# A change to a kernel

A Trainium2 kernel in raw Bass. Each change is traced through the code before it is run; then its result is given, and at the end why.

## The inputs

The reference program's inputs, by name, type and shape:

~~~text
L0_attn_hidden_states: float32 [8, 2048, 256]
L0_attn_in_proj_w: float32 [1024, 256]
L0_attn_conv1d_w: float32 [512, 4]
L0_attn_conv1d_b: float32 [512]
L0_attn_x_proj_w: float32 [48, 512]
L0_attn_dt_proj_w: float32 [512, 16]
L0_attn_dt_proj_b: float32 [512]
L0_attn_A_log: float32 [512, 16]
L0_attn_D_param: float32 [512]
L0_attn_out_proj_w: float32 [256, 512]
L0_ffn_gate_w: float32 [8, 256]
L0_ffn_ln_w: float32 [256]
L0_ffn_ln_b: float32 [256]
L0_ffn_fc1s: float32 [8, 1024, 256]
L0_ffn_b1s: float32 [8, 1024]
L0_ffn_fc2s: float32 [8, 256, 1024]
L0_ffn_b2s: float32 [8, 256]
~~~

## The kernel

This version passes the check below. Parts that the changes do not touch are left out, as marked.

~~~python
from contextlib import ExitStack
import concourse.bass as bass
from concourse import mybir
F32 = mybir.dt.float32
BF16 = mybir.dt.bfloat16
I32 = mybir.dt.int32
ALU = mybir.AluOpType
ACT = mybir.ActivationFunctionType
AX = mybir.AxisListType
P = 128
CH = 512
NB = CH // P
LN_EPS = 1e-5
class Alloc:
    def __init__(self, nc, ctx):
        self.nc, self.ctx = nc, ctx
    def sb(self, name, shape, dt=F32):
        return self.ctx.enter_context(self.nc.sbuf_tensor(name, shape, dt))
    def ps(self, name, shape, dt=F32):
        return self.ctx.enter_context(self.nc.psum_tensor(name, shape, dt))
    def sem(self, name):
        return self.ctx.enter_context(self.nc.semaphore(name))
STEPS = [(0, "X", 0), (0, "X", 1), (1, "X", 2), (1, "X", 3), (2, "Y", 0), (2, "C", 0),
         (3, "Y", 1), (3, "C", 1), (4, "Y", 2), (4, "C", 2), (5, "Y", 3), (5, "C", 3), (6, "T", 0), (6, "T", 1),
         (7, "XP", 0), (8, "CT", 0), (8, "D", 0), (9, "D", 1), (9, "D", 2), (10, "D", 3), (10, "L", 0),
         (11, "Z", 0), (11, "Z", 1), (12, "Z", 2), (12, "Z", 3), (13, "O", 0), (14, "O", 1)]
SPARE = 2
DA_RING, HT_RING = 4, 4
GROUP = {"X": "front", "C": "front", "XP": "front", "CT": "front", "D": "front", "Z": "front",
         "Y": "post1", "O": "post1", "T": "post2", "L": "post2"}
BANK = {(kind, i): n % SPARE for n, (_, kind, i) in enumerate(STEPS)}
ORDER = {g: [(k, i) for _, k, i in STEPS if GROUP[k] == g] for g in ("front", "post1", "post2")}
N_FRONT, N_POST1 = len(ORDER["front"]), len(ORDER["post1"])
LAG = {"front": -1, "post1": 1, "post2": 2}
DU = [("delta", 0), ("delta", 1), ("du", 0), ("delta", 2), ("du", 1), ("delta", 3), ("du", 2), ("du", 3)]
DU_AT = {14: (0, 1, 2, 3), 15: (4, 5, 6, 7)}
GATE_AT = 5
SILU_AT, SILU_Z_AT, SOFTPLUS_AT, DOUBLE_AT, ROUTER_EXP_AT = 7, 1, 12, 5, 13
NORM_AT, ROUTER_AT, ROUTER_END_AT, STATS_AT = 3, 11, 14, 15
def steps_of(groups):
    return [(slot, kind, i) for slot, kind, i in STEPS if GROUP[kind] in groups]
def last_use(m, ring):
    return next(k for k in range(1, 64) if (m - k) % 64 % ring == m % ring)
def nth(kind, i):
    return ORDER[GROUP[kind]].index((kind, i)) + 1
def stage1(nc, d, n_chunks, per_batch):
    DT, NS = 4, 16
    FR, P1, P2 = "front", "post1", "post2"
    BS = 4
    SM = 5
    assert per_batch % 4 == 0
    with ExitStack() as ctx:
        a = Alloc(nc, ctx)
        ident = a.sb("ident", [P, P])
        win = a.sb("win", [P, 2, 1024])
        wconv = a.sb("wconv", [P, DT, 4])
        conv = a.sb("conv", [P, DT, 4, P])
        wx = a.sb("wx", [P, DT, 48])
        wdt = a.sb("wdt", [16, 512])
        wo = a.sb("wo", [P, DT, 256])
        gate = a.sb("gate", [P, 2, 8])
        vecs = a.sb("vecs", [P, 3, DT])
        negA = a.sb("negA", [P, DT, NS])
        half = a.sb("half", [P, NB])
        keep_h = a.sb("keep_h", [P, 1], I32)
        keep_x = a.sb("keep_x", [P, 1], I32)
        xin = a.sb("xin", [P, 2, CH])
        xh = a.sb("xh", [P, DT, 3 + CH])
        u = [a.sb(f"u{i}", [P, DT, CH]) for i in range(2)]
        dl = [a.sb(f"dl{i}", [P, DT, CH]) for i in range(2)]
        du = [a.sb(f"du{i}", [P, DT, CH]) for i in range(2)]
        sz = [a.sb(f"sz{i}", [P, DT, CH]) for i in range(2)]
        xdbl = a.sb("xdbl", [48, CH])
        ct = [a.sb(f"ct{i}", [P, NB, NS]) for i in range(2)]
        bb = [a.sb(f"bb{i}", [P, BS, CH]) for i in range(2)]
        dbu = [a.sb(f"dbu{i}", [P, DT, CH]) for i in range(2)]
        h = [a.sb(f"h{i}", [P, DT, CH]) for i in range(2)]
        hlast = a.sb("hlast", [P, NS, DT])
        carry = a.sb("carry", [P, NS, DT])
        acc = [a.sb(f"acc{i}", [P, NB, 512]) for i in range(2)]
        g = a.sb("g", [P, DT, CH])
        xres = a.sb("xres", [P, NB, 256])
        stats = a.sb("stats", [P, NB, 6])
        mv = a.sb("mv", [P, NB, 2])
        ve = a.sb("ve", [P, NB])
        rstd = a.sb("rstd", [P, NB])
        shift = a.sb("shift", [P, NB])
        x2 = a.sb("x2", [P, NB, 256])
        x1t = x2[:].rearrange("p (i b) f -> p i (b f)", i=2)
        lg = a.sb("lg", [P, NB, 8])
        mx = a.sb("mx", [P, NB])
        ssum = a.sb("ssum", [P, NB])
        da = [(a.ps if i < 2 else a.sb)(f"da{i}", [P, CH]) for i in range(DA_RING)]
        ht = [a.ps(f"ht{i}", [P, 512]) for i in range(HT_RING)]
        spare = [a.ps(f"spare{i}", [P, 512]) for i in range(SPARE)]
        S = a.sem
        te_passed, dve_passed, sp_passed = S("te_passed"), S("dve_passed"), S("sp_passed")
        loaded, ident_ok = S("weights_loaded"), S("ident_ready")
        set_ok, negA_ok, conv_ok = S("constants_set"), S("negA_ready"), S("conv_ready")
        exp_done, dbu_done, scan_done, tr_done, mac_done = (
            S("exp_done"), S("dbu_done"), S("scan_done"), S("turned"), S("mac_done"))
        last_saved, carry_ok, halo_ok = S("last_saved"), S("carry_ready"), S("halo_ready")
        keep_h_ok, keep_x_ok = S("keep_h_toggled"), S("keep_x_toggled")
        pe = {FR: S("pe_front"), P1: S("pe_post1"), P2: S("pe_post2")}
        out_of = {FR: S("front_evacuated"), P1: S("post1_evacuated"), P2: S("post2_evacuated")}
        silu_u, silu_z, soft = S("silu_u"), S("silu_z"), S("softplus_steps")
        du_ok, gated, var_ok, rstd_ok = S("du_steps"), S("gated"), S("variance_ready"), S("rstd_ready")
        stats_ok, normed, doubled = S("stats_steps"), S("x1_ready"), S("x1_doubled")
        shift_ok = S("shift_ready")
        exp_l, sm = S("router_exp"), S("router_steps")
        xin_in, xres_in, b_out, b_in = (
            S("xin_in"), S("xres_in"), S("b_out"), [S(f"b_in{i}") for i in range(2)])
        x1_out, x2_out = S("x1_out"), S("x2_out")
        def step_done(kind, i, c):
            grp = GROUP[kind]
            k = c - LAG[grp]
            if kind == "L":
                return sm, k * SM + 2
            per = {FR: N_FRONT, P1: N_POST1, P2: 2}[grp]
            return out_of[grp], k * per + nth(kind, i)
        def pe_done(kind, i, c):
            grp = GROUP[kind]
            return pe[grp], (c - LAG[grp]) * len(ORDER[grp]) + nth(kind, i)
        with nc.Block() as block:
            @block.sync
            def _(sp):
                for dst, src in ((win, d["win"]), (wconv, d["wconv"]), (wx, d["wx"]), (wdt, d["wdt"]),
                                 (wo, d["wo"]), (gate, d["gate"]), (vecs, d["vecs"]), (negA, d["alog"])):
                    sp.dma_start(dst[:], src).then_inc(loaded, 16)
                def load_xin(f):
                    sp.dma_start(xin[:], d["xt"][:, bass.ds(f * CH, CH)].rearrange("(k p) t -> p k t", p=P)
                                 ).then_inc(xin_in, 16)
                def b_write(f, q):
                    s, v = step_done("XP", 0, f - 1)
                    sp.wait_ge(s, v)
                    sp.dma_start(d["b_rows"][q], xdbl[16:32, :]).then_inc(b_out, 16)
                def b_read(f, q, part):
                    if part == 0:
                        sp.wait_ge(b_out, 16 * f + 16)
                        sp.sem_inc(sp_passed, 1)
                    if not (isinstance(f, int) and f == 0 and part < 2):
                        sp.wait_ge(dbu_done, f * NS + (part - 1) * BS)
                    sp.dma_start(bb[part % 2][:], d["b_rows"][q, BS * part:BS * part + BS, :].partition_broadcast(P)
                                 ).then_inc(b_in[part % 2], 16)
                def chunk(c, q, groups, more, scan=True):
                    if scan:
                        b_read(c, q, 2)
                    if P2 in groups:
                        sp.wait_ge(normed, c - 1)
                        sp.dma_start(rows(d["x1s"], c - 2)[:, :, 0:256], xres[:]).then_inc(x1_out, 16)
                        sp.wait_ge(doubled, c - 1)
                        sp.dma_start(rows(d["acc"], c - 2), x2[:]).then_inc(x2_out, 16)
                    if P1 in groups:
                        if P2 in groups:
                            s, v = pe_done("T", 1, c)
                            sp.wait_ge(s, v)
                            sp.sem_inc(sp_passed, 1)
                            sp.wait_ge(x1_out, 16 * (c - 1))
                        sp.dma_start(xres[:], rows(d["x"], c - 1)).then_inc(xres_in, 16)
                    if scan:
                        b_read(c, q, 3)
                    if FR in groups:
                        b_write(c + 1, 1 - q)
                        b_read(c + 1, 1 - q, 0)
                        if more:
                            s, v = pe_done("Z", 3, c)
                            sp.wait_ge(s, v)
                            load_xin(c + 2)
                        b_read(c + 1, 1 - q, 1)
                def rows(t, c):
                    return t[bass.ds(c * CH, CH), :].rearrange("(b p) f -> p b f", p=P)
                load_xin(0)
                b_write(0, 0)
                b_read(0, 0, 0)
                b_read(0, 0, 1)
                s, v = pe_done("Z", 3, -1)
                sp.wait_ge(s, v)
                load_xin(1)
                chunk(0, 0, (FR,), True)
                chunk(1, 1, (FR, P1), True)
                with sp.Fori(1, n_chunks // 2 - 1) as j:
                    chunk(2 * j, 0, (FR, P1, P2), True)
                    chunk(2 * j + 1, 1, (FR, P1, P2), True)
                chunk(n_chunks - 2, 0, (FR, P1, P2), False)
                chunk(n_chunks - 1, 1, (P1, P2), False)
                chunk(n_chunks, 0, (P1, P2), False, False)
                chunk(n_chunks + 1, 1, (P2,), False, False)
                sp.wait_ge(x1_out, 16 * n_chunks)
                sp.wait_ge(x2_out, 16 * n_chunks)
            @block.gpsimd
            def _(pool):
                pool.memset(ident[:], 0.0).then_inc(ident_ok, 1)
                pool.memset(half[:], -0.5).then_inc(set_ok, 1)
                pool.memset(keep_h[:], -1).then_inc(keep_h_ok, 1)
                pool.memset(keep_x[:], -1).then_inc(keep_x_ok, 1)
                pool.wait_ge(ident_ok, 1)
                pool.affine_select(out=ident[:], in_=ident[:], compare_op=ALU.not_equal, fill=1.0, base=0,
                                   pattern=[[-1, P]], channel_multiplier=1).then_inc(ident_ok, 1)
                def delta_u(f, q, pieces):
                    for k in pieces:
                        what, dt = DU[k]
                        if k == 0:
                            pool.wait_ge(soft, 2 * f + 2)
                        if what == "delta":
                            pool.tensor_tensor(dl[q][:, dt, :], dl[q][:, dt, :], du[q][:, dt, :],
                                               ALU.add).then_inc(du_ok, 1)
                        else:
                            pool.wait_ge(du_ok, f * len(DU) + DU.index(("delta", dt)) + 1)
                            pool.tensor_tensor(du[q][:, dt, :], dl[q][:, dt, :], u[q][:, dt, :],
                                               ALU.mult).then_inc(du_ok, 1)
                def gating(c, q, i):
                    s, v = step_done("Y", i, c)
                    pool.wait_ge(s, v)
                    if i == 0:
                        pool.wait_ge(silu_z, c)
                    pool.tensor_tensor(g[:, i, :], g[:, i, :], sz[q][:, i, :], ALU.mult).then_inc(gated, 1)
                def chunk(c, q, groups, scan=True):
                    for n in range(NS if scan else 1):
                        if scan:
                            if n == 0:
                                pool.wait_ge(du_ok, (c + 1) * len(DU))
                            part, m = divmod(n, BS)
                            if m == 0:
                                pool.wait_ge(b_in[part % 2], 16 * (c * (NS // BS // 2) + part // 2) + 16)
                            if not (isinstance(c, int) and c == 0 and n < 2):
                                pool.wait_ge(scan_done, (c * NS + n - 1) * DT)
                            pool.tensor_tensor(dbu[n % 2][:], du[q][:],
                                               bb[part % 2][:, m:m + 1, :].to_broadcast([P, DT, CH]),
                                               ALU.mult).then_inc(dbu_done, 1)
                        if P2 in groups and n == (1 if scan else 0):
                            pool.wait_ge(var_ok, c - 1)
                            pool.tensor_tensor(rstd[:], ve[:], half[:], ALU.pow).then_inc(rstd_ok, 1)
                        if P1 in groups:
                            for i in range(DT):
                                if n == GATE_AT + i or not scan:
                                    gating(c, 1 - q, i)
                        if FR in groups and n in DU_AT:
                            delta_u(c + 1, 1 - q, DU_AT[n])
                chunk(0, 0, (FR,))
                chunk(1, 1, (FR, P1))
                with pool.Fori(1, n_chunks // 2 - 1) as j:
                    chunk(2 * j, 0, (FR, P1, P2))
                    chunk(2 * j + 1, 1, (FR, P1, P2))
                chunk(n_chunks - 2, 0, (FR, P1, P2))
                chunk(n_chunks - 1, 1, (P1, P2))
                chunk(n_chunks, 0, (P1, P2), False)
                chunk(n_chunks + 1, 1, (P2,), False)
            @block.scalar
            def _(act):
                act.wait_ge(loaded, 16 * 8)
                act.activation(negA[:], negA[:], ACT.Exp).then_inc(negA_ok, 1)
                act.wait_ge(negA_ok, 1)
                act.mul(negA[:], negA[:], -1.0).then_inc(negA_ok, 1)
                act.wait_ge(negA_ok, 2)
                def exps(c, q, n):
                    for dt in range(DT):
                        e = (c * NS + n) * DT + dt
                        if n == 0:
                            act.wait_ge(du_ok, c * len(DU) + DU.index(("delta", dt)) + 1)
                        m = n * DT + dt
                        if not (isinstance(c, int) and c == 0 and m < DA_RING):
                            act.wait_ge(scan_done, e - last_use(m, DA_RING) + 1)
                        act.activation(da[m % DA_RING][:], dl[q][:, dt, :], ACT.Exp,
                                       scale=negA[:, dt, n:n + 1]).then_inc(exp_done, 1)
                def save_last(c, n):
                    act.wait_ge(scan_done, (c * NS + n + 1) * DT)
                    act.copy(hlast[:, n, :], h[n % 2][:, :, CH - 1]).then_inc(last_saved, 1)
                def evacuate(kind, i, c, q):
                    bank = spare[BANK[kind, i]]
                    s, v = pe_done(kind, i, c)
                    act.wait_ge(s, v)
                    done = out_of[GROUP[kind]]
                    f = c + 1
                    if kind == "X":
                        if i == 0:
                            act.wait_ge(halo_ok, f + 1)
                        act.copy(xh[:, i, 3:], bank[:]).then_inc(done, 1)
                    elif kind == "C":
                        if not (isinstance(c, int) and c < 1):
                            s, v = step_done("Y", i, c)
                            act.wait_ge(s, v)
                        act.activation(u[q][:, i, :], bank[:], ACT.Identity,
                                       bias=vecs[:, 0, i:i + 1]).then_inc(done, 1)
                    elif kind == "Z":
                        if i == 0 and not (isinstance(c, int) and c < 1):
                            act.wait_ge(gated, DT * c)
                        act.copy(sz[q][:, i, :], bank[:]).then_inc(done, 1)
                    elif kind == "XP":
                        if not (isinstance(f, int) and f == 0):
                            act.wait_ge(b_out, 16 * f)
                        act.copy(xdbl[:], bank[0:48, :]).then_inc(done, 1)
                    elif kind == "CT":
                        act.copy(ct[q][:], bank[:, 0:NB * 48].rearrange("p (b r) -> p b r", b=NB)[:, :, 32:48]
                                 ).then_inc(done, 1)
                    elif kind == "D":
                        if not (isinstance(f, int) and f < 2):
                            act.wait_ge(dbu_done, (f - 1) * NS)
                        act.activation(dl[q][:, i, :], bank[:], ACT.Abs, bias=vecs[:, 1, i:i + 1])
                        act.activation(du[q][:, i, :], bank[:], ACT.Relu,
                                       bias=vecs[:, 1, i:i + 1]).then_inc(done, 1)
                    elif kind == "T":
                        if i == 0:
                            act.wait_ge(x2_out, 16 * (c - 1))
                        act.copy(x1t[:, i, :], bank[:]).then_inc(done, 1)
                def silu_of_u(f, q):
                    s, v = step_done("C", 3, f - 1)
                    act.wait_ge(s, v)
                    act.activation(u[q][:], u[q][:], ACT.Silu).then_inc(silu_u, 1)
                def silu_of_z(c, q):
                    s, v = step_done("Z", 3, c - 1)
                    act.wait_ge(s, v)
                    act.activation(sz[q][:], sz[q][:], ACT.Silu).then_inc(silu_z, 1)
                def softplus(f, q):
                    s, v = step_done("D", 3, f - 1)
                    act.wait_ge(s, v)
                    act.activation(dl[q][:], dl[q][:], ACT.Exp, scale=-1.0).then_inc(soft, 1)
                    act.wait_ge(soft, 2 * f + 1)
                    act.activation(dl[q][:], dl[q][:], ACT.Ln, bias=1.0).then_inc(soft, 1)
                def chunk(c, q, groups, scan=True):
                    todo = steps_of(groups)
                    for n in range(NS + 2):
                        if scan and n < NS:
                            exps(c, q, n)
                            if n > 0:
                                save_last(c, n - 1)
                        if n == 0 and not (isinstance(c, int) and c == 0) and (scan or P1 in groups and P2 in groups):
                            save_last(c - 1, NS - 1)
                        for slot, kind, i in todo:
                            if slot == n - 2 and kind not in ("Y", "O", "L"):
                                evacuate(kind, i, c, 1 - q)
                        if n == SILU_AT:
                            if FR in groups:
                                silu_of_u(c + 1, 1 - q)
                        if n == SILU_Z_AT and scan:
                            silu_of_z(c, q)
                        if n == SOFTPLUS_AT and FR in groups:
                            softplus(c + 1, 1 - q)
                        if n == NORM_AT + 1 and P2 in groups:
                            act.wait_ge(shift_ok, c - 1)
                            for b in range(NB):
                                last = act.activation(xres[:, b, :], xres[:, b, :], ACT.Identity,
                                                      bias=shift[:, b:b + 1], scale=rstd[:, b:b + 1])
                            last.then_inc(normed, 1)
                        if n == DOUBLE_AT and P2 in groups:
                            act.wait_ge(normed, c - 1)
                            act.mul(x2[:], xres[:], 2.0).then_inc(doubled, 1)
                        if n == ROUTER_EXP_AT and P2 in groups:
                            act.wait_ge(sm, (c - 2) * SM + 2)
                            act.activation(lg[:], lg[:], ACT.Exp).then_inc(exp_l, 1)
                for _, kind, i in steps_of((FR,)):
                    if (kind, i) == ("XP", 0):
                        silu_of_u(0, 0)
                    evacuate(kind, i, -1, 0)
                    if (kind, i) == ("D", 3):
                        softplus(0, 0)
                chunk(0, 0, (FR,))
                chunk(1, 1, (FR, P1))
                with act.Fori(1, n_chunks // 2 - 1) as j:
                    chunk(2 * j, 0, (FR, P1, P2))
                    chunk(2 * j + 1, 1, (FR, P1, P2))
                chunk(n_chunks - 2, 0, (FR, P1, P2))
                chunk(n_chunks - 1, 1, (P1, P2))
                chunk(n_chunks, 0, (P1, P2), False)
                chunk(n_chunks + 1, 1, (P2,), False)
            @block.tensor
            def _(te):
                te.wait_ge(loaded, 16 * 8)
                te.wait_ge(ident_ok, 2)
                te.wait_ge(conv_ok, 1)
                def step(kind, i, c, q, prev):
                    bank = spare[BANK[kind, i]]
                    if prev:
                        s, v = step_done(*prev)
                        te.wait_ge(s, v)
                    f, p = c + 1, c - 1
                    done = pe[GROUP[kind]]
                    if kind in ("X", "Z"):
                        if kind == "X" and i == 0:
                            te.wait_ge(xin_in, 16 * f + 16)
                        col = (512 if kind == "Z" else 0) + i * P
                        for k in range(2):
                            last = te.matmul(bank[:], win[:, k, col:col + P], xin[:, k, :],
                                             start=k == 0, stop=k == 1)
                    elif kind == "C":
                        s, v = step_done("X", i, c)
                        te.wait_ge(s, v)
                        for k in range(4):
                            last = te.matmul(bank[:], conv[:, i, k, :], xh[:, i, k:k + CH],
                                             start=k == 0, stop=k == 3)
                    elif kind == "XP":
                        te.wait_ge(silu_u, f + 1)
                        for k in range(DT):
                            last = te.matmul(bank[0:48, :], wx[:, k, :], u[q][:, k, :],
                                             start=k == 0, stop=k == DT - 1)
                    elif kind == "CT":
                        s, v = step_done("XP", 0, c)
                        te.wait_ge(s, v)
                        te.sem_inc(te_passed, 1)
                        for b in range(NB):
                            last = te.transpose(bank[:, b * 48:b * 48 + 48], xdbl[:, b * P:(b + 1) * P],
                                                ident[0:48, 0:48])
                    elif kind == "D":
                        last = te.matmul(bank[:], wdt[:, i * P:(i + 1) * P], xdbl[0:16, :],
                                         start=True, stop=True)
                    elif kind == "Y":
                        if i == 0:
                            te.wait_ge(mac_done, c * NS * NB)
                        for b in range(NB):
                            last = te.transpose(bank[:, b * P:(b + 1) * P], acc[q][:, b, i * P:(i + 1) * P],
                                                ident[:])
                    elif kind == "O":
                        if i == 0:
                            te.wait_ge(gated, DT * (p + 1))
                        for b in range(2):
                            for k in range(DT):
                                t0 = (2 * i + b) * P
                                last = te.matmul(bank[:, b * 256:(b + 1) * 256], g[:, k, t0:t0 + P], wo[:, k, :],
                                                 start=k == 0, stop=k == DT - 1)
                    elif kind == "T":
                        if i == 0:
                            te.wait_ge(normed, c - 1)
                        for b in range(2):
                            for k in range(2):
                                last = te.transpose(bank[:, (2 * b + k) * P:(2 * b + k + 1) * P],
                                                    xres[:, 2 * i + b, k * P:(k + 1) * P], ident[:])
                    elif kind == "L":
                        s, v = step_done("T", 1, c)
                        te.wait_ge(s, v)
                        for b in range(NB):
                            for k in range(2):
                                o = (2 * (b % 2) + k) * P
                                last = te.matmul(bank[:, b * 8:b * 8 + 8], x1t[:, b // 2, o:o + P], gate[:, k, :],
                                                 start=k == 0, stop=k == 1)
                    last.then_inc(done, 1)
                def turn(c, n, blocks):
                    for b in blocks:
                        m = n * NB + b
                        if b == 0:
                            te.wait_ge(scan_done, c * NS * DT + n * DT + DT)
                        if not (isinstance(c, int) and c == 0 and m < HT_RING):
                            te.wait_ge(mac_done, c * NS * NB + m - last_use(m, HT_RING) + 1)
                        for dt in range(DT):
                            last = te.transpose(ht[m % HT_RING][:, dt * P:(dt + 1) * P],
                                                h[n % 2][:, dt, b * P:(b + 1) * P], ident[:])
                        last.then_inc(tr_done, 1)
                def chunk(c, q, groups, before, scan=True):
                    todo, used = steps_of(groups), steps_of(before)
                    for n in range(NS):
                        if scan:
                            turn(c, n, range(HT_RING))
                        for k, (slot, kind, i) in enumerate(todo):
                            if slot != n:
                                continue
                            same = [(x, y, c) for _, x, y in todo[:k] if BANK[x, y] == BANK[kind, i]]
                            wrap = [(x, y, c - 1) for _, x, y in used if BANK[x, y] == BANK[kind, i]]
                            prev = (same or wrap or [None])[-1]
                            step(kind, i, c, 1 - q, prev)
                        if scan:
                            turn(c, n, range(HT_RING, NB))
                prev_of = {}
                for _, kind, i in steps_of((FR,)):
# ... lines 462 to 473 left out
            def _(dve):
# ... lines 475 to 482 left out
                for what, dt in DU:
                    if what == "delta":
                        dve.tensor_tensor(dl[0][:, dt, :], dl[0][:, dt, :], du[0][:, dt, :], ALU.add).then_inc(du_ok, 1)
                    else:
                        dve.wait_ge(du_ok, DU.index(("delta", dt)) + 1)
                        dve.tensor_tensor(du[0][:, dt, :], dl[0][:, dt, :], u[0][:, dt, :], ALU.mult).then_inc(du_ok, 1)
                def scans(c, q, n):
                    unit = c * NS + n
                    first = isinstance(c, int) and c == 0
                    dve.wait_ge(dbu_done, unit + 1)
                    if not (first and n < 2):
                        dve.wait_ge(tr_done, (unit - 1) * NB)
                        dve.wait_ge(last_saved, unit - 1)
                    for dt in range(DT):
                        dve.wait_ge(exp_done, unit * DT + dt + 1)
                        start = 0.0 if first else (carry if q == 0 else hlast)[:, n, dt:dt + 1]
                        dve.tensor_tensor_scan(h[n % 2][:, dt, :], da[(n * DT + dt) % DA_RING][:],
                                              dbu[n % 2][:, dt, :], start, ALU.mult, ALU.add).then_inc(scan_done, 1)
                def macs(c, q, n):
                    unit = c * NS + n
                    for b in range(NB):
                        dve.wait_ge(tr_done, unit * NB + b + 1)
                        cc = ct[q][:, b, n:n + 1]
                        if n == 0:
                            if b == 0:
                                s, v = step_done("CT", 0, c - 1)
                                dve.wait_ge(s, v)
                                if not (isinstance(c, int) and c < 2):
                                    dve.wait_ge(pe[P1], (c - 2) * N_POST1 + nth("Y", 3))
                            ins = dve.tensor_scalar(acc[q][:, b, :], ht[(n * NB + b) % HT_RING][:], cc, None, ALU.mult)
                        else:
                            dve.wait_ge(mac_done, (unit - 1) * NB + b + 1)
                            ins = dve.scalar_tensor_tensor(acc[q][:, b, :], ht[(n * NB + b) % HT_RING][:], cc, acc[q][:, b, :],
                                                          ALU.mult, ALU.add)
                        ins.then_inc(mac_done, 1)
                def post1_step(kind, i, c, q):
# ... lines 519 to 522 left out
                    if kind == "Y":
                        if i == 0 and not (isinstance(c, int) and c == 1):
                            dve.wait_ge(pe[P1], (p - 1) * N_POST1 + nth("O", 1))
                        dve.scalar_tensor_tensor(g[:, i, :], u[q][:, i, :], vecs[:, 2, i:i + 1], bank[:],
                                                ALU.mult, ALU.add).then_inc(out_of[P1], 1)
                    else:
                        if i == 0:
                            dve.wait_ge(xres_in, 16 * c)
                        x = xres[:, 2 * i:2 * i + 2, :].rearrange("p b f -> p (b f)")
                        dve.tensor_tensor(x, bank[:], x, ALU.add).then_inc(out_of[P1], 1)
                def layer_stats(c):
                    p = c - 1
                    s, v = step_done("O", 1, c)
                    dve.wait_ge(s, v)
                    if not (isinstance(c, int) and c == 1):
                        dve.wait_ge(rstd_ok, p)
                    for b in range(NB):
# ... lines 540 to 548 left out
                def layer_shift(c):
                    r = c - 2
                    dve.wait_ge(rstd_ok, r + 1)
                    dve.scalar_tensor_tensor(shift[:], mv[:, :, 0], -1.0, rstd[:], ALU.mult, ALU.mult
                                             ).then_inc(shift_ok, 1)
                def router(c, part):
                    r = c - 2
                    if part == 0:
# ... lines 557 to 562 left out
                        ins.then_inc(sm, 1)
                    else:
                        dve.wait_ge(exp_l, r + 1)
                        dve.reduce_sum(ssum[:], lg[:], AX.X).then_inc(sm, 1)
# ... lines 567 to 569 left out
                        dve.tensor_tensor(d["scores"][:, bass.ds(r * NB, NB), :], lg[:],
                                         ssum[:].unsqueeze(2).to_broadcast([P, NB, 8]), ALU.mult).then_inc(sm, 1)
                def chunk(c, q, groups, j, scan=True):
                    first = isinstance(c, int) and c == 0
                    todo = [(s, k, i) for s, k, i in steps_of(groups) if k in ("Y", "O")]
                    if scan and q == 0 and not first:
                        dve.wait_ge(last_saved, c * NS)
                        dve.wait_ge(keep_h_ok, j)
                        dve.tensor_scalar(carry[:].rearrange("p n d -> p (n d)").bitcast(I32),
                                         hlast[:].rearrange("p n d -> p (n d)").bitcast(I32),
                                         keep_h[:, 0:1], None, ALU.bitwise_and).then_inc(carry_ok, 1)
                        dve.wait_ge(carry_ok, j)
                        dve.tensor_scalar(keep_h[:], keep_h[:], -1, None, ALU.bitwise_xor).then_inc(keep_h_ok, 1)
                    for n in range(NS):
                        at = n - 1 if scan else n
                        summed = None
                        if scan and n > 0:
                            summed = (c, q, n - 1)
                        elif n == 0 and not first and (scan or P1 in groups and P2 in groups):
                            summed = (c - 1, 1 - q, NS - 1)
                        if scan:
                            scans(c, q, n)
                            if n == 0 and FR in groups:
                                halo(c + 1, 1 - q, j)
                        if summed:
                            macs(*summed)
                        for slot, kind, i in todo:
                            if slot == at and kind == "Y":
                                post1_step(kind, i, c, 1 - q)
                        for slot, kind, i in todo:
                            if slot == at and kind == "O":
                                post1_step(kind, i, c, 1 - q)
                        if P2 in groups and n == NORM_AT:
                            layer_shift(c)
                        if P2 in groups and n == ROUTER_AT:
                            router(c, 0)
                        if P2 in groups and n == ROUTER_END_AT:
                            router(c, 1)
                        if P1 in groups and n == STATS_AT:
                            layer_stats(c)
                def halo(f, q, j):
                    s, v = pe_done("C", 3, f - 2)
                    dve.wait_ge(s, v)
                    dst, src = xh[:, :, 0:3], xh[:, :, CH:CH + 3]
                    if q == 1:
                        dve.tensor_copy(dst, src).then_inc(halo_ok, 1)
                    else:
                        dve.wait_ge(keep_x_ok, j + 1)
                        dve.tensor_scalar(dst.bitcast(I32), src.bitcast(I32), keep_x[:, 0:1], None,
                                         ALU.bitwise_and).then_inc(halo_ok, 1)
                        dve.wait_ge(halo_ok, f + 1)
                        dve.tensor_scalar(keep_x[:], keep_x[:], -1, None, ALU.bitwise_xor).then_inc(keep_x_ok, 1)
# ... lines 622 to 631 left out
def stage2(nc, d, n_tok):
    E, G = 8, 16
    SL = n_tok // (G * P)
    J = SL * P
    K = n_tok // E
    BITS = 30
    with ExitStack() as ctx:
# ... lines 639 to 641 left out
        before = a.sb("groups_before", [P, P])
# ... lines 643 to 656 left out
        off = a.sb("off", [P, 1])
        big = [a.ps(f"big{i}", [P, 512]) for i in range(2)]
        tot = a.ps("tot", [P, 4])
        made, const_ok, mats = a.sem("masks_made"), a.sem("constants2"), a.sem("masks_ready")
        counted_take = a.sem("count_compared")
# ... lines 662 to 671 left out
            def _(sp):
                sp.dma_start(d["x1s"][:, 256:264].rearrange("(b p) e -> p b e", p=P), d["scores"]).then_inc(stored, 16)
                sp.wait_ge(stored, 16)
# ... lines 675 to 764 left out
def stage3(nc, d, n_tok):
    E, G = 8, 16
    SL = n_tok // (G * P)
    K = n_tok // E
    NT = K // P
    NG = NT // 4
    FM = 8
    HR = 4
    FR = mybir.dt.float32r
    assert NG == 4 and SL == 8
    with ExitStack() as ctx:
# ... lines 776 to 806 left out
        ot = [a.sb(f"ot{i}", [P, 4, 256]) for i in range(2)]
        tp = [a.ps(f"tp{i}", [P, 512]) for i in range(2)]
        f1 = [a.ps(f"f1_{i}", [P, 512]) for i in range(2)]
        f2 = [a.ps(f"f2_{i}", [P, 512]) for i in range(2)]
        lists = a.ps("lists", [P, 32])
        S = a.sem
        pool_passed, dve_passed = S("pool_passed3"), S("dve_passed3")
# ... lines 814 to 826 left out
        def rest_done(m, grp):
            who = "dve" if m in tiles_of["dve"] else "pool"
            return h_rest[who], grp * len(tiles_of[who]) + tiles_of[who].index(m) + 1
        def rest_of_hidden(eng, who, m, grp):
            eng.wait_ge(gelu_ok, grp * FM + m + 1)
            eng.tensor_tensor(hbl[:, m, :], hraw[:, m % HR, :], hbh[:, m, :].bitcast(F32),
                              ALU.subtract).then_inc(h_rest[who], 1)
        def flat(t):
            return t[:].rearrange("p k f -> p (k f)")
        with nc.Block() as block:
            def run(eng, prologue, step):
                prologue()
                for p in range(2):
                    for t in range(NG):
                        step(p, t, p, True, 2)
                with eng.Fori(1, E // 2 - 1) as j:
                    for p in range(2):
                        for t in range(NG):
                            step(2 * j + p, t, p, True, 2)
                for p in range(2):
                    for t in range(NG):
                        step(E - 2 + p, t, p, p == 0, min(2, NG - 1 - t) if p else 2)
            @block.sync
            def _(sp):
                sp.dma_start(ln[:], d["ln"]).then_inc(small_in, 16)
                sp.dma_start(b2[:].rearrange("p e f -> p (e f)"), d["b2"].partition_broadcast(P)).then_inc(small_in, 16)
                def load_weights(e, which):
                    if not (isinstance(e, int) and e == 0 and which == 0):
                        sp.wait_ge(w_rest, 2 * e + which)
                    src = d[("w1", "w2")[which]][bass.ds(e, 1)].rearrange("a p k f -> p (a k f)")
                    sp.dma_start(wraw[:], src).then_inc(w_in, 16)
                def load_bias(e, p):
                    sp.dma_start(b1[p][:], d["b1"][bass.ds(e, 1)].rearrange("a p k -> p (a k)")).then_inc(b1_in[p], 16)
                def prologue():
                    load_weights(0, 0)
                    load_bias(0, 0)
                    load_weights(0, 1)
                def step(e, t, p, following, ahead):
                    if not following:
                        return
                    if t == 0:
                        load_weights(e + 1, 0)
                        sp.wait_ge(f2_ok, e * NT + 4)
                        load_bias(e + 1, 1 - p)
                    if t == 1:
                        load_weights(e + 1, 1)
                run(sp, prologue, step)
            @block.gpsimd
            def _(pool):
# ... lines 876 to 883 left out
                def gather(e, t, p):
                    grp = e * NG + t
                    if t == 0:
                        pool.wait_ge(idx_ok, e + 1)
                    if not isinstance(e, int) or e > 0:
                        pool.wait_ge(ot_ok, grp - 3)
                    pool.sem_inc(pool_passed, 1)
                    for b in range(4):
                        pool.indirect_dma_start(
                            out=xg[t][:, b, :], out_offset=None, in_=d["x1s"],
                            in_offset=bass.IndirectOffsetOnAxis(ap=idx[p][:, 4 * t + b:4 * t + b + 1], axis=0),
                        ).then_inc(gathered[t], 16)
                def power(grp):
                    pool.wait_ge(var_ok, grp + 1)
                    pool.tensor_tensor(rstd[:], ve[:], half[:], ALU.pow).then_inc(rstd_ok, 1)
                def prologue():
                    gather(0, 0, 0)
                    gather(0, 1, 0)
                    power(0)
                def step(e, t, p, following, ahead):
# ... lines 904 to 908 left out
                    if ahead >= 2:
                        if t + 2 < NG:
                            gather(e, t + 2, p)
                        else:
                            gather(e + 1, t + 2 - NG, 1 - p)
                    pool.wait_ge(ot_ok, grp + 1)
# ... lines 915 to 927 left out
            def _(act):
                act.wait_ge(small_in, 32)
                def turn_out(grp):
                    for k in range(2):
                        act.wait_ge(tp_ok, 2 * grp + k + 1)
                        if not isinstance(grp, int) or grp > 0:
                            act.wait_ge(yt_rest, 2 * (grp - 1) + k + 1)
                        for out in (yt, yth):
                            last = act.activation(out[:, k, :], tp[k][:], ACT.Identity, bias=ln[:, 1, k:k + 1],
                                                  scale=ln[:, 0, k:k + 1])
                        last.then_inc(yt_ok, 1)
                def step(e, t, p, following, ahead):
# ... lines 940 to 942 left out
                    for m in range(FM):
                        act.wait_ge(f1_ok, grp * FM + m + 1)
                        if m == 0 and not (isinstance(e, int) and grp == 0):
                            act.wait_ge(f2_ok, grp * 4)
                        if m >= HR or not (isinstance(e, int) and grp == 0):
                            s, v = rest_done((m - HR) % FM, grp if m >= HR else grp - 1)
                            act.wait_ge(s, v)
                        for out in (hraw[:, m % HR, :], hbh[:, m, :]):
# ... lines 951 to 956 left out
            def _(te):
                te.wait_ge(ident_ok, 1)
                def token_list(e, slabs):
                    for s in slabs:
                        te.wait_ge(oh_ok, e * SL + s + 1)
                        if s == 0:
                            te.wait_ge(rhs_ok, 3 * e + 3)
                        for g in range(G):
                            last = te.matmul(lists[:], onehot[s % 2][:, g, :],
                                             rhs[:, s, g].rearrange("p a t -> p (a t)"),
                                             start=s == 0 and g == 0, stop=s == SL - 1 and g == G - 1)
                        last.then_inc(oh_used, 1)
                def turn(grp):
                    te.wait_ge(xn_ok, grp + 1)
                    for k in range(2):
                        if not isinstance(grp, int) or grp > 0:
                            te.wait_ge(yt_ok, 2 * (grp - 1) + k + 1)
                        for b in range(4):
                            last = te.transpose(tp[k][:, b * P:(b + 1) * P], xn[:, b, k * P:(k + 1) * P], ident[:])
                        last.then_inc(tp_ok, 1)
                def prologue():
                    token_list(0, range(SL))
                    turn(0)
                def step(e, t, p, following, ahead):
# ... lines 981 to 984 left out
                    for m in range(FM):
                        if m >= 2 or not (isinstance(e, int) and grp == 0):
                            te.wait_ge(gelu_ok, grp * FM + m - 1)
                        parts = [(w, y, k) for k in range(2) for w, y in (
# ... lines 989 to 997 left out
                    for b in range(4):
                        if not (isinstance(e, int) and grp == 0) and b % 2 == 0:
                            te.wait_ge(biased, 2 * (grp - 1) + b // 2 + 1)
                        rows = slice(b * P, (b + 1) * P)
# ... lines 1002 to 1018 left out
            def _(dve):
# ... lines 1020 to 1024 left out
                def list_rhs(e):
                    hi = d["hi"][:, :, bass.ds(e, 1), :].rearrange("p s a g -> p s (a g)")
                    if not (isinstance(e, int) and e == 0):
                        dve.wait_ge(oh_used, e * SL)
                        dve.wait_ge(rhs_ok, 3 * e)
                    dve.tensor_tensor(isin[:], hi.unsqueeze(3).to_broadcast([P, SL, G, 16]),
                                      count[:, 0:16].unsqueeze(1).unsqueeze(1).to_broadcast([P, SL, G, 16]),
                                      ALU.is_equal).then_inc(rhs_ok, 1)
                    dve.wait_ge(rhs_ok, 3 * e + 1)
                    dve.tensor_tensor(rhs[:, :, :, 0, :], isin[:], blk[:].unsqueeze(3).to_broadcast([P, SL, G, 16]),
                                      ALU.mult).then_inc(rhs_ok, 1)
                    dve.tensor_scalar(rhs[:, :, :, 1, :], isin[:], pid[:, 0:1], None, ALU.mult).then_inc(rhs_ok, 1)
                def list_onehot(e, s):
                    if not (isinstance(e, int) and e == 0 and s < 2):
                        dve.wait_ge(oh_used, e * SL + s - 1)
                    lo = d["lo"][:, s, bass.ds(e, 1), :].rearrange("p a g -> p (a g)")
                    dve.tensor_tensor(onehot[s % 2][:], lo.unsqueeze(2).to_broadcast([P, G, P]),
                                      count[:].unsqueeze(1).to_broadcast([P, G, P]), ALU.is_equal).then_inc(oh_ok, 1)
                def list_index(e, p):
                    dve.wait_ge(oh_used, (e + 1) * SL)
                    dve.tensor_copy(idxf[:], lists[:, 16:32]).then_inc(idxf_ok, 1)
                    dve.wait_ge(idxf_ok, e + 1)
                    if not isinstance(e, int) or e > 1:
                        for k in range(NG):
                            dve.wait_ge(added[k], 64 * (e - 1))
                    dve.scalar_tensor_tensor(idx[p][:], lists[:, 0:16], float(P), idxf[:], ALU.mult, ALU.add
                                             ).then_inc(idx_ok, 1)
                def row_stats(grp, e, r):
                    dve.wait_ge(gathered[r], 64 * (e + 1))
                    if not isinstance(grp, int) or grp > 0:
                        dve.wait_ge(rstd_ok, grp)
                    for b in range(4):
                        last = dve.bn_stats(stats[:, b, :], xg[r][:, b, 0:256])
                    last.then_inc(st, 1)
                def variance(grp):
                    dve.wait_ge(st, 2 * grp + 1)
                    dve.sem_inc(dve_passed, 1)
                    for b in range(4):
                        last = dve.bn_aggr(mv[:, b, :], stats[:, b, :])
                    last.then_inc(st, 1)
                    dve.wait_ge(st, 2 * grp + 2)
                    dve.tensor_scalar(ve[:], mv[:, :, 1], LN_EPS, None, ALU.add).then_inc(var_ok, 1)
                def normalise(grp, r):
                    if not isinstance(grp, int) or grp > 0:
                        dve.wait_ge(tp_ok, 2 * grp)
                    dve.wait_ge(rstd_ok, grp + 1)
                    for b in range(4):
                        last = dve.tensor_scalar(xn[:, b, :], xg[r][:, b, 0:256], mv[:, b, 0:1], rstd[:, b:b + 1],
                                                 ALU.subtract, ALU.mult)
                    last.then_inc(xn_ok, 1)
                def split_weights(e, p, which):
                    upper = flat((w1h, w2h)[which][p])
                    dve.wait_ge(w_in, 16 * (2 * e + which) + 16)
                    dve.tensor_copy(upper, wraw[:]).then_inc(w_upper, 1)
                    dve.wait_ge(w_upper, 2 * e + which + 1)
                    dve.tensor_tensor(flat((w1l, w2l)[which][p]), wraw[:], upper.bitcast(F32), ALU.subtract
                                      ).then_inc(w_rest, 1)
                def rest_of_input(grp):
                    for k in range(2):
                        dve.wait_ge(yt_ok, 2 * grp + k + 1)
                        dve.tensor_tensor(ytl[:, k, :], yt[:, k, :], yth[:, k, :].bitcast(F32), ALU.subtract
                                          ).then_inc(yt_rest, 1)
                def prologue():
                    list_rhs(0)
                    for s in range(SL):
                        if s in (3, 6):
                            split_weights(0, 0, s // 3 - 1)
                        list_onehot(0, s)
                    list_index(0, 0)
                    row_stats(0, 0, 0)
                    variance(0)
                    normalise(0, 0)
                    rest_of_input(0)
                def step(e, t, p, following, ahead):
# ... lines 1099 to 1118 left out
                    if ahead >= 1:
                        rest_of_input(grp + 1)
                    if not isinstance(e, int) or grp > 1:
                        dve.wait_ge(added[(t - 2) % NG], 64 * (e + (1 if t >= 2 else 0)))
                    for i in range(2):
                        dve.wait_ge(f2_ok, grp * 4 + 2 * i + 2)
# ... lines 1125 to 1132 left out
def stage4(nc, d, n_tok):
    R, NBUF = 4, 8
# ... lines 1135 to 1154 left out
            def _(sp):
                def load(i, b):
                    sp.dma_start(x[b][:], view[bass.ds(i, 1)].rearrange("a p r f -> p (a r) f")).then_inc(x_in[b], 16)
                for b in range(NBUF):
                    load(b, b)
                with sp.Fori(1, n // NBUF) as j:
                    for b in range(NBUF):
                        sp.wait_ge(x_out[b], 16 * j)
                        load(NBUF * j + b, b)
# ... lines 1164 to 1178 left out
            def _(pool):
                pool.memset(half[:], -0.5).then_inc(half_ok, 1)
                pool.wait_ge(half_ok, 1)
                with pool.Fori(0, n // NBUF) as j:
                    for b in range(NBUF):
                        pool.wait_ge(var_ok, NBUF * j + b + 1)
                        pool.tensor_tensor(rstd[b][:], ve[b][:], half[:], ALU.pow).then_inc(rstd_ok, 1)
            @block.vector
            def _(dve):
                def row_stats(i, j, b):
                    dve.wait_ge(x_in[b], 16 * (j + 1))
                    for r in range(R):
                        last = dve.bn_stats(stats[:, r, :], x[b][:, r, :])
                    last.then_inc(st, 1)
                    dve.wait_ge(st, 2 * i + 1)
                    dve.sem_inc(passed, 1)
                    for r in range(R):
                        last = dve.bn_aggr(mv[b][:, r, :], stats[:, r, :])
                    last.then_inc(st, 1)
                    dve.wait_ge(st, 2 * i + 2)
                    dve.tensor_scalar(ve[b][:], mv[b][:, :, 1], LN_EPS, None, ALU.add).then_inc(var_ok, 1)
                def norm(i, b):
                    dve.wait_ge(rstd_ok, i + 1)
                    dve.scalar_tensor_tensor(shift[b][:], mv[b][:, :, 0], -1.0, rstd[b][:], ALU.mult, ALU.mult
                                             ).then_inc(shift_ok, 1)
# ... lines 1204 to 1212 left out
def program(nc, d, n_tok, n_batch):
    with ExitStack() as ctx:
        a = Alloc(nc, ctx)
        d["scores"] = a.sb("scores", [P, n_tok // P, 8])[:]
        stage1(nc, d, n_tok // CH, n_tok // n_batch // CH)
        d["lo"] = a.sb("lo", [P, n_tok // (16 * P), 8, 16], BF16)[:]
        d["hi"] = a.sb("hi", [P, n_tok // (16 * P), 8, 16], BF16)[:]
        stage2(nc, d, n_tok)
        stage3(nc, d, n_tok)
        stage4(nc, d, n_tok)
def kernel(**inputs):
# ... lines 1224 to 1232 left out
    def tiles(w, n):
        return c(w.reshape((n, P) + w.shape[1:]).swapaxes(0, 1))
# ... lines 1235 to 1247 left out
    d = {k: nc.dram_tensor(f"in_{k}", v.shape, F32, kind="ExternalInput").ap() for k, v in arrays.items()}
    d["b_rows"] = nc.dram_tensor("b_rows", [2, 16, CH], F32).ap()
    d["x1s"] = nc.dram_tensor("x1_scores", [n_tok, 264], F32).ap()
    d["acc"] = nc.dram_tensor("sums", [n_tok, dm], F32).ap()
    d["out"] = nc.dram_tensor("out", [n_tok, dm], F32, kind="ExternalOutput").ap()
# ... lines 1253 to 1256 left out
~~~

## The check

Each version is built for the chip and then run in the instruction-level simulator with its race detector on. The run must end, and the outputs must be finite and agree with the reference within bounds. A version can fail by a data race, a semaphore race, a deadlock, NaN or inf, wrong values, a read of memory that it has not written, or a refusal by the build. The simulator fills memory that was never written with NaN and refuses most reads of bytes that still belong to an earlier tile.

## Change 1, to the kernel above

~~~diff
--- before.py
+++ after.py
@@ -25,7 +25,7 @@
          (7, "XP", 0), (8, "CT", 0), (8, "D", 0), (9, "D", 1), (9, "D", 2), (10, "D", 3), (10, "L", 0),
          (11, "Z", 0), (11, "Z", 1), (12, "Z", 2), (12, "Z", 3), (13, "O", 0), (14, "O", 1)]
 SPARE = 2
-DA_RING, HT_RING = 4, 4
+DA_RING, HT_RING = 2, 4
 GROUP = {"X": "front", "C": "front", "XP": "front", "CT": "front", "D": "front", "Z": "front",
          "Y": "post1", "O": "post1", "T": "post2", "L": "post2"}
 BANK = {(kind, i): n % SPARE for n, (_, kind, i) in enumerate(STEPS)}
@@ -90,7 +90,7 @@
         lg = a.sb("lg", [P, NB, 8])
         mx = a.sb("mx", [P, NB])
         ssum = a.sb("ssum", [P, NB])
-        da = [(a.ps if i < 2 else a.sb)(f"da{i}", [P, CH]) for i in range(DA_RING)]
+        da = [a.ps(f"da{i}", [P, CH]) for i in range(DA_RING)]
         ht = [a.ps(f"ht{i}", [P, 512]) for i in range(HT_RING)]
         spare = [a.ps(f"spare{i}", [P, 512]) for i in range(SPARE)]
         S = a.sem
~~~

### Trace

1. The diff, hunk by hunk.
   - Hunk 1: `DA_RING` goes from 4 to 2. It feeds the list `da`, the index `% DA_RING` in `exps` and `scans`, the guard `m < DA_RING`, and `last_use(m, DA_RING)` in the wait on `scan_done`. `HT_RING` stays 4.
   - Hunk 2: `da` becomes two PSUM tensors [P, 512] fp32. The SBUF tensors da2 and da3 disappear.

2. Space and operands. The PSUM tensors are 2 `da`, 4 `ht` and 2 `spare`, each 512 × 4 = 2048 bytes, so eight banks of eight. SBUF shrinks by 4096 bytes per partition. `act.activation(da[...])` writes fp32 to PSUM. In `tensor_tensor_scan`, `da` is the PSUM input while `dbu` and the start scalar are in SBUF, so there is one PSUM tensor input. The Trainium skill page "PSUM — Partial Sum Buffer" allows a VectorE instruction at most one tensor input from PSUM. This closes.

3. Does slot reuse race? For ring 2, `last_use(m, 2)` gives k = 2: (m-2) % 64 keeps the parity of m, also at m = 0 and 1. The ACT wait becomes `scan_done >= e - 1`, so scan e-2, the last reader of that bank, is complete before exp e. DVE waits `exp_done >= e + 1` before scan e. One bank is therefore never written and read together. At c = 0, m = 0 and 1 skip the wait and start on unused banks. No race is found here.

4. Does the tighter wait close a cycle inside a unit? At c = 0, n = 0, exps 0 and 1 run freely; exp 2 waits `scan_done >= 1`. Scan 0 needs `dbu_done >= 1` and `exp_done >= 1`, which do not depend on exp 2. Exp 3 waits for scan 1. This runs.
   A middle unit, c = 0, n = 5: exp 22 waits `scan_done >= 21`, which is scan (n=5, dt=0). `scans` first waits `last_saved >= 4`, the saves of units 0 to 3. ACT issued save 3 in iteration 4, before the exps of n = 5. It also waits `tr_done >= 16`, the turns of units 0 to 3. PE steps between those turns need evacuations that ACT performs two iterations after their slot, for example XP of slot 7 in iteration 9. CT of slot 8 needs it, then turn 9 follows, and scan 11 needs turn 9. It closes for n = 5.

5. Chunk boundary into c = 1, q = 1. Exp 66 waits `scan_done >= 65`, the scan (1, 0, dt=0). DVE skips the carry block, since `scan and q == 0` is false. `scans` waits `dbu_done >= 17`, `tr_done >= 60` and `last_saved >= 15`. The fifteenth save is unit 14, issued by ACT in iteration 15 of chunk 0. Unit 15's save follows the exps of (1, 0), but this scan does not need it. This boundary runs.

6. Chunk boundary into c = 2, q = 0. Is the save of the last unit needed sooner here? DVE, before any scan of the chunk, runs `if scan and q == 0 and not first: dve.wait_ge(last_saved, c * NS)`, which is 32. Value 32 is reached only by the save of unit 31, (1, 15).
   In ACT, chunk 1 issues saves under `scan and n < NS` and `n > 0` as `save_last(c, n - 1)`. Iteration 15 issues unit 30; iterations 16 and 17 issue none. Unit 31 is saved in chunk 2, iteration 0, by `save_last(c - 1, NS - 1)`, which stands after `exps(c, q, n)`.

7. The exps of (2, 0) start at e = 128. dt = 0 waits `scan_done >= 127` and dt = 1 waits 128, both met by chunk 1's scans. dt = 2 has e = 130 and waits `scan_done >= 129`. Count 129 is scan (2, 0, dt=0), which DVE issues only after `last_saved >= 32`. The 32nd increment stands behind exp 130 on ACT. ACT waits for DVE, and DVE waits for ACT. With ring 4, exp 130 waited for 127 and exp 131 for 128, both from chunk 1, so the cycle is new.

8. Can another increment break it? `last_saved` is incremented only in `save_last`, and `scan_done` only in `scans`, as printed. ACT is strict FIFO, and its waits hold its own stream. Does the trip exist? `per_batch % 4 == 0` gives at least 4 chunks: c = 2 is either the first `Fori` trip or `chunk(n_chunks - 2, 0, ...)`. In both, `first` is false. The cycle is reached.

9. Remaining places. The left-out lines in `post1_step`, `layer_stats` and `router` contribute no increment to these two semaphores that the printed code shows, and the cycle needs none of them. `ht` and `spare` keep their rings and waits.

10. Weighing. Space, operands and bank reuse close. The ACT-DVE cycle at the third chunk holds on every schedule and precedes any output comparison. The forecast is a deadlock, with ACT at `scan_done >= 129` and DVE at `last_saved >= 32`.

Verdict before the run: it deadlocks (chance of passing: 2 in 100).

### Result

The version deadlocked.

~~~text
DeadlockException: Deadlock detected!
simulate(): machine quiescent with 7 timeline(s) still parked — deadlock:
  Core 0: DVE waits for ACT, ACT waits for DVE.
  The program has branches, so an instruction said to be still to come may never run.
  Core 0: DVE is stuck at I-6781 (EventSemaphore, just before kernel.py:578): last_saved (Sem113) is 31 and must be >= 32. ACT I-1394 (TensorCopy, kernel.py:267) would add 1, but comes 5 instructions after I-1377, where ACT is stuck; 64 more instructions would add to it.
  Core 0: ACT is stuck at I-1377 (Activation, kernel.py:263): scan_done (Sem110) is 128 and must be >= 129. DVE I-6799 (TensorScalarPtr, kernel.py:499) would add 1, but comes 7 instructions after I-6781, where DVE is stuck; 255 more instructions would add to it.
  Core 0: PE is stuck at I-3706 (RegisterAlu, just before kernel.py:443): scan_done (Sem110) is 128 and must be >= 132. DVE I-6799 (TensorScalarPtr, kernel.py:499) would add 1, but comes 7 instructions after I-6781, where DVE is stuck; 255 more instructions would add to it.
  Core 0: SP is stuck at I-110 (DMACopy, kernel.py:143): dbu_done (Sem109) is 34 and must be >= 36. PL I-428 (TensorTensor, kernel.py:227) adds 1 on each pass of its loop, and PL is stuck in that loop at I-442; 63 more instructions would add to it.
  Core 0: PL is stuck at I-442 (TensorTensor, kernel.py:227): scan_done (Sem110) is 128 and must be >= 132. DVE I-6799 (TensorScalarPtr, kernel.py:499) would add 1, but comes 7 instructions after I-6781, where DVE is stuck; 255 more instructions would add to it.
~~~

## Trying a fix

Steps 6 and 7 found this fault: I-6781 wants `last_saved` 32, I-1377 wants `scan_done` 129, and the save at kernel.py:267 stands behind the exps. That save can be moved ahead of `exps(c, q, 0)`; the chunk's carry needs all 32, so DVE's wait cannot be lowered.

~~~diff
--- before.py
+++ after.py
@@ -320,10 +320,10 @@
                     todo = steps_of(groups)
                     for n in range(NS + 2):
+                        if n == 0 and not (isinstance(c, int) and c == 0) and (scan or P1 in groups and P2 in groups):
+                            save_last(c - 1, NS - 1)
                         if scan and n < NS:
                             exps(c, q, n)
                             if n > 0:
                                 save_last(c, n - 1)
-                        if n == 0 and not (isinstance(c, int) and c == 0) and (scan or P1 in groups and P2 in groups):
-                            save_last(c - 1, NS - 1)
                         for slot, kind, i in todo:
                             if slot == n - 2 and kind not in ("Y", "O", "L"):
~~~

The moved save waits only for the previous chunk's 64 scans, whose exps ACT has already issued, so `last_saved` reaches 32 before exp 130. The saves keep their order and count, and no tensor is added. Inside a chunk, scan n needs saves and turns up to n-2, which ACT's work through iteration n-1 permits. The remaining risk is a later cycle through a left-out wait in `post1_step`, `layer_stats` or `router`; it looks small. Chance of passing: 93 in 100.

The patched version passed the check.

The pass confirms that the moved save cures the deadlock, and that no later cycle through `post1_step`, `layer_stats` or `router` appeared; the patched version was not run on a chip. Both PSUM `da` tensors and the ring of 2 stay. The overlap given up is at each later scanning chunk's start: exp dt = 0 now stands behind a save that waits for all scans of the previous chunk, also where q = 1 and no carry wait demands it.

## Why change 1 failed

The rule that decides the case comes from the code: a wait must not need an increment that stands, in program order or through another engine, behind the waiting instruction. With a ring of 4, the four exps of n = 0 needed only scans of the previous chunk, so the save could stand behind them. A chip would be harmed too, since the Trainium skill page "PSUM — Partial Sum Buffer" gives ScalarE a strict FIFO queue; not run.

The trace in hindsight. The forecast of the deadlock was right. Step 7 decided it, resting on step 6, and both hold. The failing run also bears out step 5, since it passed the boundary into the second chunk, and the part of step 4 about turns and evacuations, since the first two chunks completed their 128 scans. Step 9 touched left-out lines, but the cycle does not depend on them. The patched version's pass found no race in the bank reuse of step 3 and no fault in the operands of step 2.

To carry over. When a ring between two engines is made shallower, recompute how far the producer runs ahead at each chunk boundary, and check whether an increment the consumer needs first now stands behind the producer's blocked instruction.
